# A change to a kernel

A Trainium2 kernel in Tile. Each change is traced through the code before it is run; then its result is given, and at the end why.

## The inputs

The reference program's inputs, by name, type and shape:

~~~text
L0_attn_hidden_states: float32 [4, 256, 512]
L0_attn_Wq: float32 [512, 512]
L0_attn_Wk: float32 [128, 512]
L0_attn_Wv: float32 [128, 512]
L0_attn_Wo: float32 [512, 512]
L0_ffn_w_gate: float32 [8, 170, 64]
L0_ffn_w_up: float32 [8, 170, 64]
L0_ffn_w_down: float32 [8, 64, 170]
L1_attn_Wq: float32 [512, 512]
L1_attn_Wk: float32 [512, 512]
L1_attn_Wv: float32 [512, 512]
L1_attn_Wo: float32 [512, 512]
L1_ffn_qweight: int32 [64, 512]
L1_ffn_qzeros: int32 [4, 64]
L1_ffn_scales: float16 [4, 512]
L1_ffn_g_idx: int32 [512]
L1_ffn_bias: float16 [512]
L2_attn_Wq: float32 [512, 512]
L2_attn_Wk: float32 [512, 128]
L2_attn_Wv: float32 [512, 128]
L2_attn_Wo: float32 [512, 512]
L2_ffn_w1: float32 [1792, 512]
L2_ffn_w1_scale: float32 [14, 4]
L2_ffn_w3: float32 [1792, 512]
L2_ffn_w3_scale: float32 [14, 4]
L2_ffn_w2: float32 [512, 1792]
L2_ffn_w2_scale: float32 [4, 14]
L3_attn_Wq: float32 [512, 512]
L3_attn_Wk: float32 [512, 128]
L3_attn_Wv: float32 [512, 128]
L3_attn_Wo: float32 [512, 512]
L3_ffn_U1: float32 [512, 128]
L3_ffn_V1: float32 [128, 2752]
L3_ffn_U2: float32 [1376, 128]
L3_ffn_V2: float32 [128, 512]
L3_ffn_b1: float32 [2752]
L3_ffn_b2: float32 [512]
~~~

## The kernel

This version passes the check below. Parts that the changes do not touch are left out, as marked.

~~~python
import math
from contextlib import ExitStack
import numpy as np
import concourse.bass as bass
import concourse.tile as tile
from concourse import mybir
from concourse.masks import make_identity
F32 = mybir.dt.float32
F32R = mybir.dt.float32r
BF16 = mybir.dt.bfloat16
F16 = mybir.dt.float16
I32 = mybir.dt.int32
# ... lines 13 to 17 left out
P = 128
D = 512
NB = 4
S = 256
NH = 32
# ... lines 23 to 26 left out
KROWS = 105
# ... lines 28 to 84 left out
def prep(inp):
    f = {k: np.asarray(v) for k, v in inp.items()}
    wall, where = [], {}
    def add(name, arr):
        where[name] = (sum(a.shape[0] for a in wall), arr.shape[0])
        wall.append(np.ascontiguousarray(arr, dtype=arr.dtype))
# ... lines 91 to 129 left out
    wd = f["L0_ffn_w_down"]
# ... lines 131 to 133 left out
        for i, d0, n in segs:
# ... lines 135 to 165 left out
    sd = np.zeros((P, 11, 8), np.float32)
    for t, segs in enumerate(L0_TILES):
        row = 0
        for i, d0, n in segs:
# ... lines 170 to 172 left out
    rowc = np.zeros((9, 2, S), np.float32)
    for j, cut in enumerate(CUTS):
        rowc[j, 0] = (np.arange(S) < cut)
        rowc[j, 1] = np.where(np.arange(S) >= cut, -BIG, 0.0)
    rowc[6:, 1] = 1.0
    a["rowc"] = np.concatenate([np.zeros((96, 512), np.float32), rowc.reshape(9, 512)])
    m32 = np.where(np.arange(32)[None, :] > np.arange(32)[:, None], -BIG, 0.0).astype(np.float32)
    a["m32"] = np.ascontiguousarray(np.tile(m32, (1, 4)))
    a["shq"] = ((np.arange(P) % 8) * 4).astype(np.int32).reshape(P, 1)
    a["shz"] = np.tile((np.arange(8) * 4).astype(np.int32), (4, 64))
    a["gid"] = np.arange(4, dtype=np.float32).reshape(4, 1)
# ... lines 184 to 186 left out
    return a, where
class Builder:
    def __init__(self, ctx, tc, A, where, out, nlayers=4):
        self.tc, self.nc, self.A, self.where, self.out = tc, tc.nc, A, where, out
        self.ctx = ctx
# ... lines 192 to 198 stand in the diff
        self.ps = pool("ps", space=PSUM)
        self.dr = pool("dr", space=DRAM)
    def uid(self, s):
        self.n += 1
        return f"{s}_{self.n}"
    def t(self, tag, shape, dtype, bufs):
        return self.sb.tile(shape, dtype, tag=tag, name=self.uid(tag), bufs=bufs)
    def p(self, tag, bufs, shape=(P, 512), dtype=F32):
# ... lines 207 to 285 stand in the diff
        nc.gpsimd.tensor_tensor(dst[:, 1, :], src, dst[:, 0, :], ALU.subtract)
    def wtile(self):
        return self.t("w", [P, 2, 512], F32R, self.NW)
    def piece(self, name, j, scale=None):
# ... lines 290 to 296 stand in the diff
                st.rearrange("p (a b) -> p a b", a=4),
                st.rearrange("p (a b) -> p a b", a=4),
                scale.unsqueeze(2).broadcast_to([P, 4, 128]),
                ALU.mult,
            )
        w = self.wtile()
        self.split(w, st)
        return w
    def mac(self, out, lw, rw, first, last):
# ... lines 306 to 313 left out
    def norm(self, b, xs):
        nc = self.nc
        mv = self.t("mv", [P, 2, 2], F32, 2)
        for i in range(2):
            st6 = self.t("st6", [P, 6], F32, 2)
            nc.vector.bn_stats(st6, xs[i])
            nc.vector.bn_aggr(mv[:, i, :], st6)
        v = self.t("nv", [P, 2], F32, 2)
        y = self.t("ny", [P, 2], F32, 2)
        z = self.t("nz", [P, 2], F32, 2)
        nc.vector.tensor_scalar(v, mv[:, :, 1], EPS, None, ALU.add)
        yi = y.bitcast(I32)
        nc.vector.tensor_scalar(yi, v.bitcast(I32), 1, None, ALU.logical_shift_right)
        nc.vector.tensor_scalar(yi, yi, -1.0, float(0x5F3759DF), ALU.mult, ALU.add)
        for _ in range(3):
            nc.vector.tensor_tensor(z, y, y, ALU.mult)
            nc.vector.scalar_tensor_tensor(z, z, -0.5, v, ALU.mult, ALU.mult)
            nc.vector.scalar_tensor_tensor(y, z, 1.5, y, ALU.add, ALU.mult)
        xT = self.xT[b // 2]
        for i in range(2):
            xn = self.fwork()
            nc.vector.tensor_scalar(xn, xs[i], mv[:, i, 0:1], y[:, i : i + 1], ALU.subtract, ALU.mult)
            pt = self.mm()
            for kt in range(4):
                nc.tensor.transpose(pt[:, kt * P : (kt + 1) * P], xn[:, kt * P : (kt + 1) * P], self.ident)
            sl = slice((b % 2) * S + i * P, (b % 2) * S + (i + 1) * P)
            pt3 = pt.rearrange("p (k t) -> p k t", k=4)
            nc.scalar.copy(xT[:, 0, :, sl], pt3)
            nc.vector.tensor_tensor(xT[:, 1, :, sl], pt3, xT[:, 0, :, sl], ALU.subtract)
    def xt(self, pair, kt, sl=slice(0, 512)):
        return (self.xT[pair][:, 0, kt, sl], self.xT[pair][:, 1, kt, sl])
    @staticmethod
    def wk(w, kt):
# ... lines 347 to 360 stand in the diff
            t23 = t2.rearrange("p (b s) -> p b s", b=2)
            nc.vector.tensor_tensor(q3, ps3, cos[:, None, :].broadcast_to([P, 2, S]), ALU.mult)
            nc.vector.tensor_tensor(t23[0:64], ps3[64:128], sin[64:128, None, :].broadcast_to([64, 2, S]), ALU.mult)
            nc.vector.tensor_tensor(t23[64:128], ps3[0:64], sin[0:64, None, :].broadcast_to([64, 2, S]), ALU.mult)
            nc.vector.tensor_tensor(q, q, t2, ALU.add)
        nc.scalar.copy(pr[:, 0, :], q)
        nc.gpsimd.tensor_tensor(q, q, pr[:, 0, :], ALU.subtract)
        nc.vector.tensor_copy(pr[:, 1, :], q)
        nc.vector.tensor_tensor(pr[:, 2, :], q, pr[:, 1, :], ALU.subtract)
        for b in range(2):
            nc.sync.dma_start(dst[b], pr[:, :, b * S : (b + 1) * S])
    def project(self, layer, pair, W):
        nc = self.nc
        nk = 4 if layer == 1 else 1
        qd = self.dr.tile([3, P, 2, 4, S], BF16, tag="qd", name=self.uid("qd"), bufs=2)
        kd = self.dr.tile([2, nk, 3, P, S], BF16, tag=f"kd{nk}", name=self.uid("kd"), bufs=2)
        for kind, n in (("k", nk), ("q", 4)):
            for r in range(n):
                ps = self.mm()
                for kt in range(4):
                    self.mac(ps, self.wk(W[kind][r], kt), self.xt(pair, kt), kt == 0, kt == 3)
                if kind == "q":
                    dst = [qd[:, :, b, r, :].rearrange("c p s -> p c s") for b in range(2)]
                else:
                    dst = [kd[b, r].rearrange("c p s -> p c s") for b in range(2)]
                self.parts(layer, ps, dst)
        if layer != 1:
            ps = self.mm()
            for kt in range(4):
                self.mac(ps, self.wk(W["v"][0], kt), self.xt(pair, kt), kt == 0, kt == 3)
            vt = self.fwork()
            nc.scalar.copy(vt, ps)
            for b in (2 * pair, 2 * pair + 1):
# ... lines 394 to 400 stand in the diff
            if layer != 1:
                nc.tensor.transpose(pv[:, 0:P], vt[:, bb * S + kt * P : bb * S + (kt + 1) * P], self.ident)
                pv5 = pv[:, 0:P].rearrange("p (h c d) -> p h c d", h=2, d=16)
                for h in range(2):
                    nc.scalar.copy(V[0][:, kt, h, :, 16 * h : 16 * h + 16], pv5[:, h])
            else:
                tok = slice(bb * S + kt * P, bb * S + (kt + 1) * P)
                for k4 in range(4):
                    w = W["v"][k4]
                    self.mac(pv, self.xt(b // 2, k4, tok), (w[:, 0, :], w[:, 1, :]), k4 == 0, k4 == 3)
                pv5 = pv.rearrange("p (t h c d) -> p t h c d", t=4, h=2, d=16)
                for t in range(4):
                    for h in range(2):
                        nc.scalar.copy(V[t][:, kt, h, :, 16 * h : 16 * h + 16], pv5[:, t, h])
    class Unit:
        pass
    def unit_load(self, layer, b, rh, qd, kd):
        nc = self.nc
        u = self.Unit()
# ... lines 420 to 428 stand in the diff
                        u.K[r][p0 : p0 + 16 * n].rearrange("p g s -> p (g s)"),
                        src[None].broadcast_to([n, 16, 8 * S]),
                    )
        for p0, n in ((0, 3), (48, 2), (80, 1)):
            nc.sync.dma_start(
                u.Q[p0 : p0 + 16 * n],
                qd[0:n, :, bb, 2 * rh : 2 * rh + 2].rearrange("c (d g) r s -> (c d) g r s", g=8),
            )
        return u
    def unit_max(self, u):
        nc = self.nc
        Q, K, causal = u.Q, u.K, u.causal
        m = self.t("m", [P, 2, 16], F32, 2)
        kr0 = KROWS - 3
        for qt in range(2):
            nkey = P if (causal and qt == 0) else S
            nh = 512 // nkey
            for h0 in range(0, 16, nh):
                ps = self.sc()
                for j in range(nh):
                    g, r = divmod(h0 + j, 2)
# ... lines 450 to 456 stand in the diff
                    )
                ps3 = ps.rearrange("p (h k) -> p h k", k=nkey)
                if causal:
                    for i in range(4):
                        k0 = nkey - P + i * 32
# ... lines 462 to 479 left out
        for qt in range(2):
# ... lines 481 to 484 left out
    def unit_values(self, u):
        nc = self.nc
        Q, K, V, causal = u.Q, u.K, u.V, u.causal
# ... lines 488 to 504 left out
        for half in range(2):
# ... lines 506 to 538 left out
            else:
                for tt in range(2):
                    pts = []
                    for c in range(4):
# ... lines 543 to 553 left out
                        yield
                    for kt in range(2):
                        for c in range(4):
                            avmm(
                                c,
                                av[half][:, tt * S : (tt + 1) * S],
                                V[2 * u.rh + tt][:, kt, half, c, :],
                                pts[c][:, kt * S : (kt + 1) * S],
                                kt == 0,
                                kt == 1,
                            )
        num = self.work()
        nc.scalar.copy(num, av[0])
        rc = self.t("rc", [P, 16, 2], F32, 2)
        for half in range(2):
            sums = self.work()
            nc.vector.transpose(sums, av[half])
            d4 = sums.rearrange("p (b h s) -> p b h s", b=16, h=2)
            nc.vector.reciprocal(rc[:, :, half : half + 1], d4[:, :, 1 - half, 0:1])
        nc.vector.copy_predicated(num, self.hmask.broadcast_to([P, 512]), av[1])
        rx = self.work()
        nc.vector.tensor_copy(
            rx.rearrange("p (b h s) -> p b h s", b=16, h=2), rc.unsqueeze(3).broadcast_to([P, 16, 2, 16])
        )
        rt = self.work()
        nc.vector.transpose(rt, rx)
        nc.vector.tensor_tensor(num, num, rt, ALU.mult)
# ... lines 581 to 619 stand in the diff
            w = W["o"][r]
            self.mac(ps, (lhs(r, 0), lhs(r, 1)), (w[:, 0, :], w[:, 1, :]), r == 0, r == 3)
        s_out(qt, ps)
    def gated(self, pg, pu, tscale, bg=None, bu=None):
        nc = self.nc
        th = self.fwork()
        h = self.fwork()
        if bg is None:
            nc.scalar.activation(th, pg, AF.Tanh, scale=tscale)
            nc.vector.scalar_tensor_tensor(h, th, 1.0, pg, ALU.add, ALU.mult)
            nc.vector.tensor_tensor(h, h, pu, ALU.mult)
        else:
            nc.scalar.activation(th, pg, AF.Tanh, scale=tscale, bias=bg[1])
            z = self.fwork()
            nc.scalar.activation(z, pg, AF.Identity, bias=bg[0])
            nc.vector.scalar_tensor_tensor(h, th, 1.0, z, ALU.add, ALU.mult)
            nc.vector.scalar_tensor_tensor(h, pu, bu, h, ALU.add, ALU.mult)
        hs = self.t("hs", [P, 2, 512], F32R, self.NH)
        self.split(hs, h)
        return hs
    def silu_inplace(self, i):
        nc = self.nc
# ... lines 642 to 648 stand in the diff
            for tt in range(4):
                i = pair * 4 + tt
                ps = self.mm()
                n = len(wd)
                for j in range(n):
                    h = hs[pair][j]
                    sl = slice(tt * P, (tt + 1) * P)
                    self.mac(ps, (h[:, 0, sl], h[:, 1, sl]), wd[j], j == 0, j == n - 1)
                if chunk_first:
                    nc.scalar.activation(self.f[i], ps, AF.Copy if isinstance(cf, float) else AF.Identity, scale=cf)
                else:
# ... lines 660 to 665 stand in the diff
        for i in range(q):
            b = a + (n - a) // (q - i)
            out.append(range(a, b))
            a = b
        return out
    def ffn0(self):
        nc, A = self.nc, self.A
        ones = self.c.tile([P, P], F32, tag="ones", name="ones")
        nc.vector.memset(ones, 1.0)
        base = {}
        thr = self.c.tile([P, 3, 3], F32, tag="thr", name="thr")
        acc = self.t("acc3", [P, 6], F32, 1)
        nc.vector.memset(acc, 0.0)
        raw = {}
        for n, name in enumerate(("wg0", "wu0", "wd0s")):
            halves = []
            rows = 64 if n < 2 else P
            for i in range(2 if n < 2 else 1):
                r = self.wtile().bitcast(F32).rearrange("p a b -> p (a b)")[:, :680]
                nc.sync.dma_start(r, A[name][:, i * 680 : i * 680 + 680])
                nc.vector.tensor_reduce(
                    acc[:rows, 2 * n + i : 2 * n + i + 1], r[:rows], AX.X, ALU.add, apply_absolute_value=True
                )
                halves.append(r)
            pt = self.mm()
            nc.vector.tensor_tensor(acc[:, 2 * n : 2 * n + 1], acc[:, 2 * n : 2 * n + 1], acc[:, 2 * n + 1 : 2 * n + 2], ALU.add)
            nc.tensor.matmul(pt[:, 0:1], ones, acc[:, 2 * n : 2 * n + 1], start=True, stop=True)
            nc.vector.tensor_scalar(thr[:, n, 0:1], pt[:, 0:1], 1.0 / 87040.0, None, ALU.mult)
            nc.vector.tensor_scalar(thr[:, n, 1:2], thr[:, n, 0:1], 0.5, None, ALU.mult)
            nc.vector.tensor_scalar(thr[:, n, 2:3], thr[:, n, 0:1], -0.5, None, ALU.mult)
            if n < 2:
                for r in halves:
                    for c0 in (0, 340):
                        a = self.fwork()[:, :340]
                        rr = r[:, c0 : c0 + 340]
                        nc.vector.tensor_scalar(a, rr, thr[:, n, 2:3], None, ALU.is_lt)
                        nc.vector.scalar_tensor_tensor(rr, rr, thr[:, n, 1:2], a, ALU.is_gt, ALU.subtract)
                base[n] = [r.rearrange("p (j o) -> p j o", o=170) for r in halves]
        cf = self.c.tile([P, 1], F32, tag="cf0", name="cf0")
        nc.vector.tensor_tensor(cf, thr[:, 0, 0:1], thr[:, 1, 0:1], ALU.mult)
        nc.vector.scalar_tensor_tensor(cf, cf, 0.25, thr[:, 2, 0:1], ALU.mult, ALU.mult)
        chunks = self.chunks(11, self.CH)
        for ci, ch in enumerate(chunks):
            wd, hs = [], [[], []]
            for t in ch:
                w = self.wtile()
                for n in range(2):
                    wv = w[:, n, :].rearrange("p (k m) -> p k m", k=4)
                    row = 0
                    for k, d0, cnt in L0_TILES[t]:
                        for kt in range(4):
                            jj = (2 * kt) ^ k
                            nc.scalar.activation(
                                wv[:, kt, row : row + cnt],
                                base[n][jj // 4][:, jj % 4, d0 : d0 + cnt],
                                AF.Identity,
                                scale=self.sgn[:, kt * 8 + k : kt * 8 + k + 1],
# ... lines 723 to 729 stand in the diff
                    st3, st3, self.sgn[:, 32 + t * 8 : 40 + t * 8].unsqueeze(2).broadcast_to([P, 8, 64]), ALU.mult
                )
                a = self.fwork()
                nc.vector.tensor_scalar(a, st, thr[:, 2, 2:3], None, ALU.is_lt)
                if len(wd) % 2 == 0:
                    wd2 = self.wtile()
                d = wd2[:, len(wd) % 2, :]
                nc.vector.scalar_tensor_tensor(d, st, thr[:, 2, 1:2], a, ALU.is_gt, ALU.subtract)
                wd.append((d[:nrow],))
                for pair in range(2):
                    pg, pu = self.mm(), self.mm()
                    for kt in range(4):
                        self.mac(pg[:nrow], (w[:, 0, kt * P : kt * P + nrow],), self.xt(pair, kt), kt == 0, kt == 3)
                    for kt in range(4):
                        self.mac(pu[:nrow], (w[:, 1, kt * P : kt * P + nrow],), self.xt(pair, kt), kt == 0, kt == 3)
                    th = self.fwork()
                    h = self.fwork()
                    nc.scalar.activation(th[:nrow], pg[:nrow], AF.Tanh, scale=thr[:nrow, 0, 1:2])
                    nc.vector.scalar_tensor_tensor(h[:nrow], th[:nrow], 1.0, pg[:nrow], ALU.add, ALU.mult)
                    nc.vector.tensor_tensor(h[:nrow], h[:nrow], pu[:nrow], ALU.mult)
# ... lines 750 to 761 stand in the diff
        zii = zi.bitcast(I32)[:4]
        nc.vector.tensor_tensor(
            zii.rearrange("p (a b) -> p a b", b=8),
            qz.unsqueeze(2).broadcast_to([4, 64, 8]),
            shzi[:4].rearrange("p (a b) -> p a b", b=8),
# ... lines 767 to 773 stand in the diff
        nc.vector.tensor_copy(zs[:, 1, :], s16)
        gi = self.fwork().bitcast(I32)[:4]
        nc.sync.dma_start(gi, A["gi"].broadcast_to([4, 512]))
        gf = self.fwork()[:4]
        gn = self.fwork()[:4]
        nc.vector.tensor_copy(gf, gi)
        nc.vector.tensor_scalar(gn, gf, 0.0, 4.0, ALU.is_lt, ALU.mult)
        nc.vector.tensor_tensor(gf, gf, gn, ALU.add)
# ... lines 782 to 799 stand in the diff
            )
            nc.vector.tensor_tensor(qii, qii, shq.broadcast_to([P, 512]), ALU.logical_shift_right)
            nc.vector.tensor_scalar(qii, qii, 15, None, ALU.bitwise_and)
            pz, psc = self.mm(), self.mm()
            nc.tensor.matmul(pz, oh[:, kt * P : (kt + 1) * P], zs[:, 0, :], start=True, stop=True)
            nc.tensor.matmul(psc, oh[:, kt * P : (kt + 1) * P], zs[:, 1, :], start=True, stop=True)
            qf = self.fwork()
            nc.vector.tensor_copy(qf, qii)
            nc.vector.tensor_tensor(qf, qf, pz, ALU.subtract)
            w16 = self.fwork().bitcast(F16)[:, :512]
            nc.vector.tensor_tensor(w16, qf, psc, ALU.mult)
            if kt % 2 == 0:
                w2 = self.wtile()
            w = w2[:, kt % 2, :]
            nc.vector.tensor_copy(w, w16)
            ws.append(w)
        for i in range(8):
# ... lines 817 to 825 stand in the diff
        nc.sync.dma_start(
            sc.rearrange("p a b c -> p (a b c)"),
            A["s2"].rearrange("a b c -> (a b c)")[None, :].broadcast_to([P, 168]),
        )
        chunks = self.chunks(14, self.CH)
        for ci, ch in enumerate(chunks):
            hs, wd = [[], []], []
            for ft in ch:
                w1 = self.piece("w13", 2 * ft, sc[:, 0, ft, :])
                w3 = self.piece("w13", 2 * ft + 1, sc[:, 1, ft, :])
                for pair in range(2):
                    pg, pu = self.mm(), self.mm()
                    for kt in range(4):
                        self.mac(pg, self.wk(w1, kt), self.xt(pair, kt), kt == 0, kt == 3)
# ... lines 840 to 864 stand in the diff
        ztt = self.wtile().bitcast(F32)
        zt = [ztt[:, i, :] for i in range(2)]
        chunks = self.chunks(11, self.CH)
        chunks = [range(0, 2), range(2, 4), range(4, 6), range(6, 8), range(8, 10), range(10, 11)]
        for ci, ch in enumerate(chunks):
            hs = [[], []]
            for ft in ch:
                if ft % 2 == 0:
                    v1 = self.piece("fv1", ft // 2)
                o = (ft % 2) * 2
                for pair in range(2):
                    pg, pu = self.mm(), self.mm()
                    self.mac(pg, self.wk(v1, o), pr[pair], True, True)
                    self.mac(pu, self.wk(v1, o + 1), pr[pair], True, True)
# ... lines 879 to 884 stand in the diff
                ps = self.mm()
                for j, ft in enumerate(ch):
                    h = hs[pair][j]
                    self.mac(ps, self.wk(u2, ft % 4), (h[:, 0, :], h[:, 1, :]), j == 0, j == len(ch) - 1)
                if ci == 0:
                    nc.scalar.copy(zt[pair], ps)
                else:
                    nc.vector.tensor_tensor(zt[pair], ps, zt[pair], ALU.add)
        v2 = self.piece("fv2", 0)
        for pair in range(2):
            z = self.t("at", [P, 2, 512], F32R, 2)
            self.split(z, zt[pair])
            for tt in range(4):
                i = pair * 4 + tt
# ... lines 899 to 959 stand in the diff
    arrays, where = prep(inputs)
    nc = _bacc.Bacc("TRN2", target_bir_lowering=False, num_devices=1)
    A, feed = {}, {}
    for k, v in arrays.items():
        v = np.ascontiguousarray(v)
        feed[f"in_{k}_dram"] = v
        A[k] = nc.dram_tensor(f"in_{k}_dram", v.shape, mybir.dt.from_np(v.dtype), kind="ExternalInput").ap()
    out = nc.dram_tensor("out_0_dram", (1024, 512), F32, kind="ExternalOutput").ap()
    with tile.TileContext(nc) as tc, ExitStack() as ctx:
        Builder(ctx, tc, A, where, out).run()
    r = _run(nc, [feed], core_ids=[0])
    return r.results[0]["out_0_dram"].reshape(4, 256, 512)
~~~

## The check

Each version is built for the chip and then run in the instruction-level simulator with its race detector on. The run must end, and the outputs must be finite and agree with the reference within bounds. A version can fail by a data race, a semaphore race, a deadlock, NaN or inf, wrong values, a read of memory that it has not written, or a refusal by the build. The simulator fills memory that was never written with NaN and refuses most reads of bytes that still belong to an earlier tile. Tile gives a tile its slot at its first write; tiles of one tag take their slots in the order in which the code first writes them, while other ready work may be reordered; a deadlock over slots is found when the kernel is built. The race detector takes semaphore waits and drains, with what follows from them, as order. Queue order serves between TensorE's matmuls and transposes, except in the row-tile case below; on another engine it does not order a compute instruction's write after an earlier compute instruction's read, whatever the distance. It also counts as data races, when nothing orders them, two engines on one PSUM bank and 32-partition quadrant, reads included; two matmuls from different row tiles of one tiling mode into one bank and quadrant; and two Pool instructions in which different Q7 cores both read or both write the same 16 partitions, the cores being counted from each operand's start partition. A wait on an engine's compute instruction covers its earlier compute instructions. Most reads of SBUF or PSUM bytes last written under another tensor's name are refused, padding included.

## Change 1, to the kernel above

~~~diff
--- before.py
+++ after.py
@@ -192,7 +192,9 @@
         self.nl = nlayers
         self.n = 0
         self.nu = 0
-        self.NW, self.NP, self.NWK, self.NH, self.CH, self.NFK, self.NX, self.NAT = 10, 6, 4, 5, 2, 4, 2, 2
+        self.NW, self.NP, self.NWK, self.NH, self.CH, self.NFK, self.NX, self.NAT = 9, 6, 4, 4, 2, 4, 3, 2
+        self.NST, self.NPR = 2, 2
+        self.PORTION = [[14] * 5, [8] * 5, [15] * 5, [6] * 5]
         pool = lambda name, bufs=1, **k: ctx.enter_context(tc.tile_pool(name=name, bufs=bufs, **k))
         self.c = pool("const")
         self.sb = pool("sb")
@@ -207,79 +209,54 @@
         return self.ps.tile(list(shape), dtype, tag=tag, name=self.uid(tag), bufs=bufs)
     def work(self):
         return self.t("wk", [P, 512], F32, self.NWK)
-    def xtile(self):
-        return self.t("xw", [P, 2, D], F32, self.NX)
     def fwork(self):
         return self.t("fk", [P, 512], F32, self.NFK)
     def sc(self):
         return self.p("sc", 3)
     def mm(self):
         return self.p("mm", 3)
+    def ct(self, name, shape, dtype=F32):
+        return self.c.tile(shape, dtype, tag=name, name=name)
     def consts(self):
-        nc, c, A = self.nc, self.c, self.A
-        def ct(name, shape, dtype=F32):
-            return c.tile(shape, dtype, tag=name, name=name)
-        self.xd = [A["x"]] + [self.dr.tile([1024, D], F32, tag=f"xd{i}", name=f"xd{i}", bufs=1) for i in range(3)]
-        self.sd = [self.dr.tile([1024, D], F32, tag=f"sd{i}", name=f"sd{i}", bufs=1) for i in range(4)]
+        nc, A, ct = self.nc, self.A, self.ct
         self.ident = ct("ident", [P, P])
         make_identity(nc, self.ident)
         self.identb = ct("identb", [P, P], BF16)
         nc.vector.tensor_copy(self.identb, self.ident)
-        self.rope = ct("rope", [P, 4, S])
-        nc.sync.dma_start(self.rope, A["rope"])
+        self.rope = ct("rope", [P, 2, S])
         self.m32 = ct("m32", [32, 128], BF16)
-        st = self.t("st", [P, 512], F32, 2)
+        st = self.t("st", [P, 512], F32, self.NST)
         nc.sync.dma_start(st[:32, :128], A["m32"])
         nc.vector.tensor_copy(self.m32, st[:32, :128])
         self.hmask = ct("hmask", [P, 1], I32)
         nc.sync.dma_start(self.hmask, A["hmask"])
-        rowc = self.t("st", [P, 512], F32, 2)
+        rowc = self.t("st", [P, 512], F32, self.NST)
         nc.sync.dma_start(rowc[:KROWS, :], A["rowc"])
-        self.NQ = 2
-        self.Q = [ct(f"Q{i}", [P, 8, 2, S], BF16) for i in range(self.NQ)]
-        self.Kc = [ct(f"K{i}", [P, 8, S], BF16) for i in range(2)]
-        self.Vc = [ct(f"V{i}", [P, 2, 2, 4, 32], F32) for i in range(4)]
-        for i in range(self.NQ):
+        self.kc = [self.dr.tile([9, 8 * S], BF16, tag=f"kc{i}", name=f"kc{i}", bufs=1) for i in range(2)]
+        for i in range(2):
+            r = self.t("K", [P, 8, S], BF16, 4)
+            if i == 1:
+                nc.vector.memset(rowc[96:102, S:], 0.0)
+            nc.vector.tensor_copy(r[96:105], rowc[96:105, None, S:].broadcast_to([9, 8, S]))
+            nc.sync.dma_start(self.kc[i], r[96:105].rearrange("p g s -> p (g s)"))
+        self.Q = [ct(f"Q{i}", [P, 8, 2, S], BF16) for i in range(2)]
+        for q in self.Q:
             nc.vector.tensor_copy(
-                self.Q[i][96:105].rearrange("p g r s -> p (g r) s"),
-                rowc[96:105, None, 0:S].broadcast_to([9, 16, S]),
+                q[96:105].rearrange("p g r s -> p (g r) s"), rowc[96:105, None, 0:S].broadcast_to([9, 16, S])
             )
-        for v in self.Vc:
+        self.Vs = [ct(f"V{i}", [P, 2, 2, 4, 32], F32) for i in range(8)]
+        for v in self.Vs:
             nc.gpsimd.memset(v, 1.0)
-        self.krows(self.Kc, True, rowc)
         self.sgn = ct("sgn", [P, 120])
         nc.sync.dma_start(self.sgn, A["sgn"])
-        self.epsz = ct("epsz", [P, 1])
-        nc.vector.memset(self.epsz, 0.0)
-    def krows(self, tiles, causal, rowc=None):
-        nc = self.nc
-        if rowc is None:
-            rowc = self.t("st", [P, 512], F32, 2)
-            nc.sync.dma_start(rowc[:KROWS, :], self.A["rowc"])
-        if not causal:
-            nc.vector.memset(rowc[96:102, S:], 0.0)
-        for k in tiles:
-            nc.vector.tensor_copy(k[96:105], rowc[96:105, None, S:].broadcast_to([9, 8, S]))
-    def kv(self, layer):
-        nc = self.nc
-        if layer != 1:
-            if layer == 2:
-                self.krows(self.Kc, True)
-            self.K = lambda b, rh: [self.Kc[b % 2]] * 2
-            self.V = lambda b: [self.Vc[b]] * 4
-            return
-        ex = [self.t("hs", [P, 2, 512], F32R, self.NH) for _ in range(4)]
-        k2 = [e.bitcast(BF16).rearrange("p a (g s) -> p (a g) s", s=S) for e in ex[:2]]
-        v2 = []
-        for e in ex[2:]:
-            e = e.bitcast(F32)
-            nc.gpsimd.memset(e, 1.0)
-            v2 += [e[:, a, :].rearrange("p (k h c d) -> p k h c d", k=2, h=2, c=4) for a in range(2)]
-        self.krows(self.Kc + k2, False)
-        ks = [self.Kc, k2]
-        vs = [self.Vc, v2]
-        self.K = lambda b, rh: ks[rh]
-        self.V = lambda b: vs[b % 2]
+    def ktile(self, causal):
+        k = self.t("K", [P, 8, S], BF16, 4)
+        self.nc.sync.dma_start(k[96:105].rearrange("p g s -> p (g s)"), self.kc[0 if causal else 1])
+        return k
+    def V(self, layer, b):
+        if layer == 1:
+            return self.Vs[4 * (b % 2) : 4 * (b % 2) + 4]
+        return [self.Vs[(b + 4) % 8 if layer == 2 else b]] * 4
     def split(self, dst, src):
         nc = self.nc
         nc.scalar.copy(dst[:, 0, :], src)
@@ -290,7 +267,7 @@
         nc = self.nc
         i0, n = self.where[name]
         assert j < n
-        st = self.t("st", [P, 512], F32, 2)
+        st = self.t("st", [P, 512], F32, self.NST)
         nc.sync.dma_start(st, self.A["wall"][i0 + j])
         if scale is not None:
             nc.vector.tensor_tensor(
@@ -347,14 +324,13 @@
         return (w[:, 0, kt * P : (kt + 1) * P], w[:, 1, kt * P : (kt + 1) * P])
     def parts(self, layer, ps, dst):
         nc = self.nc
-        pr = self.t("pr", [P, 3, 512], BF16, 2)
+        pr = self.t("pr", [P, 3, 512], BF16, self.NPR)
         q = self.fwork()
         if layer == 1:
             nc.scalar.copy(q, ps)
         else:
-            ti = 2 if layer == 2 else 0
-            cos = self.rope[:, ti, :]
-            sin = self.rope[:, ti + 1, :]
+            cos = self.rope[:, 0, :]
+            sin = self.rope[:, 1, :]
             ps3 = ps.rearrange("p (b s) -> p b s", b=2)
             q3 = q.rearrange("p (b s) -> p b s", b=2)
             t2 = self.fwork()
@@ -394,7 +370,7 @@
                 self.values(layer, b, W, vt)
         return qd, kd
     def values(self, layer, b, W, vt):
-        nc, V = self.nc, self.V(b)
+        nc, V = self.nc, self.V(layer, b)
         bb = b % 2
         for kt in range(2):
             pv = self.sc()
@@ -420,9 +396,14 @@
         u.layer, u.b, u.rh, u.causal = layer, b, rh, layer != 1
         bb = b % 2
         self.nu += 1
-        u.Q, u.K, u.V = self.Q[self.nu % self.NQ], self.K(b, rh), self.V(b)
-        if rh == 0 or not u.causal:
-            for r in range(1 if u.causal else 2):
+        u.Q, u.V = self.Q[self.nu % 2], self.V(layer, b)
+        if rh == 1 and u.causal:
+            u.K = self.lastK
+        else:
+            n = 1 if u.causal else 2
+            u.K = [self.ktile(u.causal) for _ in range(n)] * (3 - n)
+            self.lastK = u.K
+            for r in range(n):
                 for p0, part, n in ((0, 0, 3), (48, 1, 2), (80, 2, 1)):
                     src = kd[bb, 0 if u.causal else 2 * rh + r, part].rearrange("(d g) s -> d (g s)", g=8)
                     nc.sync.dma_start(
@@ -450,7 +431,7 @@
                     nc.tensor.matmul(
                         ps[:, j * nkey : (j + 1) * nkey],
                         Q[0:kr0, g, r, qt * P : (qt + 1) * P],
-                        K[r][0:kr0, g, 0:nkey],
+                        K[r % len(K)][0:kr0, g, 0:nkey],
                         start=True,
                         stop=not causal,
                         skip_group_check=True,
@@ -581,39 +562,6 @@
         u.at = self.t("at", [P, 2, 512], F32R, self.NAT)
         self.split(u.at, num)
         yield
-    def attention(self, layer, units, W, s_out, between):
-        def both(ga, gb):
-            a = b = True
-            while a or b:
-                if b:
-                    b = next(gb, 0) is None
-                if a:
-                    a = next(ga, 0) is None
-        live = {}
-        def load(n):
-            if n < len(units):
-                b, rh = units[n]
-                if n in between:
-                    between[n]()
-                live[n] = self.unit_load(layer, b, rh, *self.scratch[b // 2])
-        load(0)
-        load(1)
-        for _ in self.unit_max(live[0]):
-            pass
-        for n in range(len(units)):
-            b, rh = units[n]
-            nxt = self.unit_max(live[n + 1]) if n + 1 < len(units) else iter(())
-            both(nxt, self.unit_values(live[n]))
-            load(n + 2)
-            if rh == 1:
-                att = [live[n - 1].at, live[n].at]
-                for qt in range(2):
-                    self.oproj(
-                        W,
-                        qt,
-                        lambda r, hl: att[r // 2][:, hl, (r % 2) * S + qt * P : (r % 2) * S + (qt + 1) * P],
-                        lambda q, ps: s_out(b, q, ps),
-                    )
     def oproj(self, W, qt, lhs, s_out):
         ps = self.sc()
         for r in range(4):
@@ -642,7 +590,6 @@
         th = self.fwork()
         nc.scalar.activation(th, self.f[i], AF.Tanh)
         nc.vector.scalar_tensor_tensor(self.f[i], th, 1.0, self.f[i], ALU.add, ALU.mult)
-        self.combine(i)
     def down(self, hs, wd, chunk_first, chunk_last, cf):
         nc = self.nc
         for pair in range(2):
@@ -660,6 +607,7 @@
                     nc.vector.scalar_tensor_tensor(self.f[i], ps, cf, self.f[i], ALU.mult, ALU.add)
                 if chunk_last:
                     self.silu_inplace(i)
+                yield
     def chunks(self, n, k):
         q = -(-n // k)
         out, a = [], 0
@@ -723,7 +671,7 @@
                             )
                         row += cnt
                     nrow = row
-                st = self.t("st", [P, 512], F32, 2)
+                st = self.t("st", [P, 512], F32, self.NST)
                 nc.sync.dma_start(st, A["wd0"][t])
                 st3 = st.rearrange("p (k o) -> p k o", k=8)
                 nc.vector.tensor_tensor(
@@ -750,12 +698,13 @@
                     h2 = self.t("hs", [P, 2, 512], F32R, self.NH)
                     self.split(h2[:nrow], h[:nrow])
                     hs[pair].append(h2[:nrow])
-            self.down(hs, wd, ci == 0, ci == len(chunks) - 1, cf)
+                    yield
+            yield from self.down(hs, wd, ci == 0, ci == len(chunks) - 1, cf)
     def ffn1(self):
         nc, A = self.nc, self.A
         qz = self.fwork().bitcast(I32)[:4, :64]
         nc.sync.dma_start(qz, A["qz"])
-        shz = self.t("st", [P, 512], F32, 2)
+        shz = self.t("st", [P, 512], F32, self.NST)
         shzi = shz.bitcast(I32)
         nc.sync.dma_start(shzi[:4], A["shz"])
         zi = self.fwork()
@@ -767,7 +716,7 @@
             ALU.logical_shift_right,
         )
         nc.vector.tensor_scalar(zii, zii, 15, None, ALU.bitwise_and)
-        zs = self.wtile()[:4]
+        zs = self.t("hs", [P, 2, 512], F32R, self.NH)[:4]
         nc.vector.tensor_scalar(zs[:, 0, :], zii, 1.0, None, ALU.add)
         s16 = self.fwork().bitcast(F16)[:4, :512]
         nc.sync.dma_start(s16, A["sc1"])
@@ -782,18 +731,18 @@
         nc.vector.tensor_scalar(gf, gf, 0.0, 3.0, ALU.max, ALU.min)
         gid = self.t("gid", [4, 1], F32, 1)
         nc.sync.dma_start(gid, A["gid"])
-        ohb = self.wtile()
+        ohb = self.t("hs", [P, 2, 512], F32R, self.NH)
         oh = ohb[:4, 0, :]
         nc.vector.tensor_scalar(oh, gf, gid, None, ALU.is_equal)
         shq = self.t("shq", [P, 1], I32, 1)
         nc.sync.dma_start(shq, A["shq"])
-        bias = self.wtile().bitcast(F32)[:, 1, :]
+        bias = self.fwork()
         b16 = self.fwork().bitcast(F16)[:, :512]
         nc.sync.dma_start(b16, A["bias1"].broadcast_to([P, 512]))
-        nc.vector.tensor_copy(bias, b16)
+        nc.vector.tensor_scalar(bias, b16, 0.5, None, ALU.mult)
         ws = []
         for kt in range(4):
-            qi = self.t("st", [P, 512], F32, 2)
+            qi = self.t("st", [P, 512], F32, self.NST)
             qii = qi.bitcast(I32)
             nc.sync.dma_start(
                 qii, A["qw"][kt * 16 : kt * 16 + 16, None, :].broadcast_to([16, 8, 512])
@@ -817,9 +766,9 @@
             ps = self.mm()
             for kt in range(4):
                 self.mac(ps, self.xt(i // 4, kt, slice((i % 4) * P, (i % 4 + 1) * P)), (ws[kt],), kt == 0, kt == 3)
-            nc.vector.tensor_tensor(self.f[i], ps, bias, ALU.add)
-            nc.gpsimd.tensor_scalar(self.f[i], self.f[i], 0.5, None, ALU.mult)
+            nc.vector.scalar_tensor_tensor(self.f[i], ps, 0.5, bias, ALU.mult, ALU.add)
             self.silu_inplace(i)
+            yield
     def ffn2(self):
         nc, A = self.nc, self.A
         sc = self.c.tile([P, 3, 14, 4], F32, tag="s2", name="s2")
@@ -840,25 +789,27 @@
                     for kt in range(4):
                         self.mac(pu, self.wk(w3, kt), self.xt(pair, kt), kt == 0, kt == 3)
                     hs[pair].append(self.gated(pg, pu, 0.5))
+                    yield
             for ft in ch:
                 w2 = self.piece("w2", ft, sc[:, 2, ft, :])
                 wd.append((w2[:, 0, :], w2[:, 1, :]))
-            self.down(hs, wd, ci == 0, ci == len(chunks) - 1, 0.25)
+            yield from self.down(hs, wd, ci == 0, ci == len(chunks) - 1, 0.25)
     def ffn3(self):
         nc, A = self.nc, self.A
         b1 = self.c.tile([P, 2, 12], F32, tag="b1", name="b1")
         nc.sync.dma_start(b1.rearrange("p a b -> p (a b)"), A["b1"])
         b1h = self.c.tile([P, 12], F32, tag="b1h", name="b1h")
         nc.vector.tensor_scalar(b1h, b1[:, 0, :], 0.5, None, ALU.mult)
-        b2 = self.wtile().bitcast(F32)[:, 0, :]
+        b2 = self.fwork()
         nc.sync.dma_start(b2, A["b2"].broadcast_to([P, 512]))
+        nc.gpsimd.tensor_scalar(b2, b2, 0.5, None, ALU.mult)
         u1 = self.piece("fu1", 0)
         pr = []
         for pair in range(2):
             ps = self.mm()
             for kt in range(4):
                 self.mac(ps, self.wk(u1, kt), self.xt(pair, kt), kt == 0, kt == 3)
-            t = self.t("hs", [P, 2, 512], F32R, self.NH)
+            t = self.wtile()
             nc.scalar.copy(t[:, 0, :], ps)
             nc.vector.tensor_tensor(t[:, 1, :], ps, t[:, 0, :], ALU.subtract)
             pr.append((t[:, 0, :], t[:, 1, :]))
@@ -879,6 +830,7 @@
                     hs[pair].append(
                         self.gated(pg, pu, 0.5, (b1[:, 0, ft : ft + 1], b1h[:, ft : ft + 1]), b1[:, 1, ft : ft + 1])
                     )
+                    yield
             if ci % 2 == 0:
                 u2 = self.piece("fu2", ci // 2)
             for pair in range(2):
@@ -899,61 +851,117 @@
                 ps = self.mm()
                 sl = slice(tt * P, (tt + 1) * P)
                 self.mac(ps, (z[:, 0, sl], z[:, 1, sl]), (v2[:, 0, :], v2[:, 1, :]), True, True)
-                nc.vector.scalar_tensor_tensor(self.f[i], ps, 0.5, b2, ALU.mult, ALU.add)
-                nc.gpsimd.tensor_scalar(self.f[i], self.f[i], 0.5, None, ALU.mult)
+                nc.vector.scalar_tensor_tensor(self.f[i], ps, 0.25, b2, ALU.mult, ALU.add)
                 self.silu_inplace(i)
+                yield
+    def xtile(self):
+        return self.t("xw", [P, D], F32, self.NX)
     def run(self):
         nc = self.nc
+        self.xd = [self.A["x"]] + [
+            self.dr.tile([1024, D], F32, tag=f"xd{i}", name=f"xd{i}", bufs=1) for i in range(3)
+        ]
+        self.sd = [self.dr.tile([1024, D], F32, tag=f"sd{i}", name=f"sd{i}", bufs=1) for i in range(4)]
         self.consts()
-        self.xT = [self.c.tile([P, 2, 4, 512], F32R, tag=f"xT{i}", name=f"xT{i}") for i in range(2)]
-        self.f = [self.c.tile([P, 512], F32, tag=f"f{i}", name=f"f{i}") for i in range(8)]
-        last = self.nl - 1
+        self.xT = [self.ct(f"xT{i}", [P, 2, 4, 512], F32R) for i in range(2)]
+        self.f = [self.ct(f"f{i}", [P, 512]) for i in range(8)]
+        nl, last = self.nl, self.nl - 1
         for b in range(4):
             xs = []
             for i in range(2):
-                xw = self.xtile()[:, 0, :]
+                xw = self.xtile()
                 nc.sync.dma_start(xw, self.xd[0][(2 * b + i) * P : (2 * b + i + 1) * P, :])
                 xs.append(xw)
             self.norm(b, xs)
-        for l in range(self.nl):
-            self.xs = {}
-            def s_out(b, qt, ps):
-                i = 2 * b + qt
+        Ws = [{} for _ in range(nl)]
+        scratch = {}
+        self.xs = {}
+        ready = [False] * nl
+        def load(l, kind):
+            n = self.where[f"{kind}{l}"][1]
+            Ws[l][kind] = [self.piece(f"{kind}{l}", j) for j in range(n)]
+        def proj(l, pair):
+            if pair == 0 and l != 1:
+                nc.sync.dma_start(self.rope, self.A["rope"][:, 2:4] if l == 2 else self.A["rope"][:, 0:2])
+            if pair == 0 or l == 1:
+                for kind in "kqv" if l != 1 else "kq":
+                    load(l, kind)
+            if l == 1 and pair == 0:
+                load(l, "v")
+            scratch[l, pair] = self.project(l, pair, Ws[l])
+        def combine(l, i, ps=None):
+            xw = self.xtile()
+            rows = slice(i * P, (i + 1) * P)
+            nc.sync.dma_start(xw, self.xd[l][rows, :])
+            t = self.fwork()
+            if ps is None:
+                nc.sync.dma_start(t, self.sd[l][rows, :])
+                nc.gpsimd.tensor_tensor(t, t, self.f[i], ALU.mult)
+            else:
+                nc.vector.tensor_tensor(t, ps, self.f[i], ALU.mult)
+            nc.gpsimd.tensor_tensor(xw, xw, t, ALU.add)
+            dst = self.out if l == last else self.xd[l + 1]
+            nc.sync.dma_start(dst[rows, :], xw)
+            self.xs[i] = xw
+            if l < last and i % 2 == 1:
+                self.norm(i // 2, [self.xs[i - 1], self.xs[i]])
+        def s_out(l, i, ps):
+            if ready[l]:
+                combine(l, i, ps)
+            else:
                 t = self.work()
                 nc.scalar.copy(t, ps)
                 nc.sync.dma_start(self.sd[l][i * P : (i + 1) * P, :], t)
-            def combine(i):
-                xw = self.xtile()
-                nc.sync.dma_start(xw[:, 0, :], self.xd[l][i * P : (i + 1) * P, :])
-                nc.sync.dma_start(xw[:, 1, :], self.sd[l][i * P : (i + 1) * P, :])
-                nc.gpsimd.tensor_tensor(xw[:, 1, :], xw[:, 1, :], self.f[i], ALU.mult)
-                nc.gpsimd.tensor_tensor(xw[:, 0, :], xw[:, 0, :], xw[:, 1, :], ALU.add)
-                dst = self.out if l == last else self.xd[l + 1]
-                nc.sync.dma_start(dst[i * P : (i + 1) * P, :], xw[:, 0, :])
-                self.xs[i] = xw[:, 0, :]
-                if l < last and i % 2 == 1:
-                    self.norm(i // 2, [self.xs[i - 1], self.xs[i]])
-            self.combine = combine
-            self.kv(l)
-            W = {}
-            self.scratch = [None, None]
-            def proj(pair):
-                if pair == 0 or l == 1:
-                    for kind in "kqv" if l != 1 else "kq":
-                        n = self.where[f"{kind}{l}"][1]
-                        W[kind] = [self.piece(f"{kind}{l}", j) for j in range(n)]
-                self.scratch[pair] = self.project(l, pair, W)
-                if pair == 0:
-                    for kind in "vo" if l == 1 else "o":
-                        W[kind] = [self.piece(f"{kind}{l}", j) for j in range(4)]
-            def vals(b):
-                if l == 1:
-                    self.values(l, b, W, None)
-            proj(0)
-            vals(0)
-            between = {2: lambda: (proj(1), vals(1)), 4: lambda: vals(2), 6: lambda: vals(3)}
-            self.attention(l, [(b, rh) for b in range(4) for rh in range(2)], W, s_out, between)
-            (self.ffn0, self.ffn1, self.ffn2, self.ffn3)[l]()
+        def both(ga, gb):
+            a = b = True
+            while a or b:
+                if b:
+                    b = next(gb, 0) is None
+                if a:
+                    a = next(ga, 0) is None
+        units = [(l, b, rh) for l in range(nl) for b in range(4) for rh in range(2)]
+        live = {}
+        def load_unit(n):
+            if n < len(units):
+                l, b, rh = units[n]
+                live[n] = self.unit_load(l, b, rh, *scratch[l, b // 2])
+        ffn = None
+        proj(0, 0)
+        load_unit(0)
+        load_unit(1)
+        for _ in self.unit_max(live[0]):
+            pass
+        for n, (l, b, rh) in enumerate(units):
+            k = n % 8
+            nxt = self.unit_max(live[n + 1]) if n + 1 < len(units) else iter(())
+            if l == 1 and rh == 0:
+                self.values(1, b, Ws[1], None)
+            both(nxt, self.unit_values(live[n]))
+            if k == 0:
+                proj(l, 1)
+                load(l, "o")
+                ffn = (self.ffn0, self.ffn1, self.ffn2, self.ffn3)[l]()
+            if k < 5:
+                for _ in range(self.PORTION[l][k]):
+                    next(ffn, None)
+            if k == 5:
+                for _ in ffn:
+                    pass
+                ready[l] = True
+                for i in range(4):
+                    combine(l, i)
+            if rh == 1:
+                att = [live[n - 1].at, live[n].at]
+                for qt in range(2):
+                    self.oproj(
+                        Ws[l],
+                        qt,
+                        lambda r, hl: att[r // 2][:, hl, (r % 2) * S + qt * P : (r % 2) * S + (qt + 1) * P],
+                        lambda q, ps: s_out(l, 2 * b + q, ps),
+                    )
+            if k == 6 and l < last:
+                proj(l + 1, 0)
+            load_unit(n + 2)
 def kernel(**inputs):
     import concourse.bacc as _bacc
     from concourse.bass_utils import run_bass_kernel_spmd as _run
~~~

### Trace

1. The diff, hunk by hunk.
- Constants: `NW` 10→9 (tag `w`), `NH` 5→4 (`hs`), `NX` 2→3 (`xw`, now [P, D]), new `NST`, `NPR`, `PORTION`.
- `consts`: half-size `rope`; DRAM rows `kc`; eight static `Vs`; K tiles become tag `K` with 4 bufs.
- `krows` and `kv` go; `ktile` and `V(layer, b)` come.
- `unit_max`: `K[r % len(K)]`.
- `attention` goes. `silu_inplace` no longer calls `combine`. `down` and the four ffns become generators.
- `ffn1`: `zs`, `ohb` move to `hs`, `bias` to `fk`; `ffn3`: `b2` to `fk`, `pr` to `w`.
- `run`: one sequence of 32 units; ffn portions are placed between units; `combine` may read PSUM directly.

2. Names and writers first. K rows: DMAs cover 0..47 (`(0, 0, 3)`), 48..79, 80..95, and `ktile` fills 96..104 from `kc`. Score matmuls use up to `KROWS`=105, so every row read is written. `kc` is written in `consts` from `r[96:105]`. In `unit_load` the inner `n` shadows the outer one; is the tile loop cut? `range(n)` is already evaluated, and `self.lastK` is already set. That closes.

3. `rope`: `proj(0,0)` loads `A["rope"][:, 0:2]` before `project`. Layer 2 rewrites it with `2:4` and layer 3 restores it; Tile tracks these overwrites of one named tile. `parts` reads planes 0 and 1. Closed.

4. V: layer 0 uses `Vs[b]`. Layer 1 uses `Vs[4*(b%2) : ...+4]`, layer 2 `(b+4) % 8`, layer 3 `Vs[b]`. All were memset to 1.0, and `values` rewrites only the 16-column data blocks at `16*h`. The sum columns stay 1. Closed.

5. Tag `K`, 4 slots: layer 1 takes two per unit. `load_unit(n + 2)` follows `unit_values(live[n])`, so units n+1 and n+2 hold 4. A crossing from layer 0 to 1 holds at most 1+2 at first. Closed.

6. Tag `xw`, 3 slots: `combine` holds `xs[i-1]` and `xs[i]` until `norm`. That is two live, and a third may start. Closed.

7. Portion count for layer 0: `chunks(11, 2)` has q = 6. The sizes are 11//6 = 1, then 10//5 = 2 five times. Yields: 11 tiles × 2 pairs = 22, plus 6 chunks × 8 = 48, total 70 = 14×5. ffn0 is therefore spread over k = 0..4, while attention of the same layer is still in progress.

8. Tag `w`, 9 slots, layer 0. `proj(0, 0)` loads k (1), q (4), v (1): 6 tiles. At k = 0 `proj(l, 1)` is their last reader, so they are released. Next `load(l, "o")` writes the o pieces. `oproj` runs `for r in range(4)` with `W["o"][r]`, so 4 pieces are held. Their last readers are the `oproj` calls at k = 7, `if rh == 1`.

9. ffn0 starts after that. `r = self.wtile().bitcast(F32)` runs twice for `wg0` and twice for `wu0`, kept in `base[n]` and read by each chunk's `nc.scalar.activation(wv..., base[n][jj // 4]...)`. That makes 4 more until the last chunk. `wd0s` takes a fifth, released after its `tensor_reduce`. At that moment 4 + 4 + 1 = 9: it fits. Afterwards 8 are held and 1 is free.

10. Chunk 0 (tile 0 only). `w = self.wtile()` takes slot 9. `wd2 = self.wtile()` needs a tenth. Does this already lock? The `mac` calls for `pg` and `pu` read `w` and `xT`, not `wd2`, so they may run ahead. `fk`: `a` is held 1, `th` and `h` 2, leaving one for the next pair. `hs`: two tiles of 4. So w is read out, released, and `wd2` takes the slot. `down` has n = 1, reads `hs` and `wd2`, then releases them. Chunk 0 gets through.

11. Chunk 1 (tiles 1 and 2). `w(1)` takes slot 9, is consumed and released; `wd2` takes it, with half 0 written for tile 1. For tile 2, `len(wd)` is 1, so `wd2` is kept and half 1 will hold tile 2. `w(2)` needs a slot: o 4 + base 4 + `wd2` 1 = 9, none free. `wd2` is released only after `down`, whose group runs j = 0 and j = 1 and reads `hs[pair][1]`. That tile comes from `pg`, `pu` of `w(2)`. So `w(2)` waits for `wd2`, and `wd2` waits for `w(2)`.

12. Can o or base leave early by reordering? Base is needed by `w(2)` itself and by later chunks. The o pieces need every `oproj` of layer 0 to have read them. Attention does not read the ffn, so units might be scheduled ahead. At k = 5, `ready[l] = True`, so `s_out` for b = 2 calls `combine(l, i, ps)`, whose `tensor_tensor(t, ps, self.f[i], ALU.mult)` needs `f[i]` from the finished ffn. Those two `sc` tiles are held. `sc()` has 3 buffers.

13. At k = 7, b = 3: `oproj` qt = 0 takes the third `sc` slot, and its `combine` also needs `f`. qt = 1 needs a fourth `sc` tile and cannot be given one. It reads all four o pieces (`r` in 0..3). So no o piece can be released before ffn0 has finished, in any order. The unprinted lines of `unit_max` and `unit_values` can only add demand here, not release o.

14. Is the count at odds with the version before? There ffn0 ran after `attention` had ended, so o was no longer held: base 4 + w + wd2 = 6 fit in 10. Now the o pieces overlap ffn0, and the need is 4 + 4 + 1 + 1 = 10 against `NW` = 9. The difference is explained by the overlap.

15. Remaining places. Layer 1: v 4 (to n with b = 3) + o 4 + two `w2` tiles in `ffn1` is also 10 unless values run early. Layer 3: o 4 + `pr` 2 + `ztt` 1 + v1 + u2 is 9, which fits. `scalar_tensor_tensor(self.f[i], ps, 0.5, bias, ...)` has one PSUM input, as the Trainium skill's PSUM page permits for VectorE. `nc.gpsimd.tensor_scalar(b2, ...)` touches SBUF only. The space change: Vs +8 KiB, K +8 KiB, w −4, hs −4, xw −2, rope −2, a growth near 4 KiB with an unprinted total.

16. Weighing: the cycle of step 11 is met in layer 0 chunk 1, and step 13 shuts the only way out by reordering, so it holds on every schedule. It is a slot deadlock, which is found when the kernel is built, before any simulated access. A space refusal is merely possible. The forecast is a deadlock over tag `w`.

Verdict before the run: it deadlocks (chance of passing: 5 in 100).

### Result

The version deadlocked.

~~~text
DeadlockException: Deadlock detected!
Tile xw_689_3405 (needed by I-3406, InstDMACopy from kernel.py::895) is waiting for a slot of tag 'xw' of pool 'sb' (bufs=3); all of that tag's slots are held by xw_673_3344, xw_675_3351, xw_687_3398.
Tile w_248_1259 (needed by I-1260, InstActivation from kernel.py::666) is waiting for a slot of tag 'w' of pool 'sb' (bufs=9); all of that tag's slots are held by w_188_1008, w_190_1013, w_192_1018, w_194_1023, w_196_1031, w_197_1034, w_203_1055, w_204_1058, w_237_1205.
Tile st_408_2041 (needed by I-2042, InstDMACopy from kernel.py::675) is waiting for a slot of tag 'st' of pool 'sb' (bufs=2); all of that tag's slots are held by st_320_1607, st_334_1675.
Tile K_888_4256 (needed by I-4257, InstDMACopy from kernel.py::254) is waiting for a slot of tag 'K' of pool 'sb' (bufs=4); all of that tag's slots are held by K_623_3120, K_816_3987, K_817_3989, K_887_4254.
If the tiles on a line above must be live at the same time, raise bufs= for their tag or give some of them another tag.
  line 976, in kernel: with tile.TileContext(nc) as tc, ExitStack() as ctx:
~~~

## Trying a fix

Step 11 found it: `w_248` is `w(2)`, and the nine holders are `o` 4, `base` 4 and `wd2` `w_237`. `NW` must be 10, which also covers step 15's layer 1 and `o` 4 plus six pieces at `k == 6`. `NX` 2 and `NST` 1 repay 4 KiB.

~~~diff
--- before.py
+++ after.py
@@ -193,6 +193,6 @@
         self.n = 0
         self.nu = 0
-        self.NW, self.NP, self.NWK, self.NH, self.CH, self.NFK, self.NX, self.NAT = 9, 6, 4, 4, 2, 4, 3, 2
-        self.NST, self.NPR = 2, 2
+        self.NW, self.NP, self.NWK, self.NH, self.CH, self.NFK, self.NX, self.NAT = 10, 6, 4, 4, 2, 4, 2, 2
+        self.NST, self.NPR = 1, 2
         self.PORTION = [[14] * 5, [8] * 5, [15] * 5, [6] * 5]
         pool = lambda name, bufs=1, **k: ctx.enter_context(tc.tile_pool(name=name, bufs=bufs, **k))
~~~

Ten slots cover each printed peak of held `w` tiles: ffn0 10, ffn1 10, the two later layer crossings 10, ffn3 9. Layer 1's k and q pieces drain as `project` reads them. `norm` needs two `xw`, and each `st` is read out before the next. Space equals the failing version's: 4 KiB added, 2 + 2 removed. That total is not known to fit, since left-out tiles count too, and a hidden fault may follow. Passing is likelier than not. Chance of passing: 66 in 100.

The patched version passed the check.

The pass confirms that ten `w` slots, two `xw` and one `st` suffice and fit the space; no count was tried alone, and the patched version was not run on a chip. It cures the fault and gives up the change's third `xw` and one `st` buffer. "`NW` must be 10" holds only while the code keeps its other tiles as they are. Holding fewer `w` tiles in `ffn0` alone would not do: at `k == 6` of layers 1 and 2 the four o pieces are held with the next layer's pieces. The piece counts are left out, but `project` indexes one k, four q and one v piece there, so those are at least six.

## Why change 1 failed

The deciding rule comes from the message and from Tile's slot ordering: once all slots of a tag are held, a tile gets one only when an earlier tile of that tag is released, so tiles that each other's last readers need must fit the tag's bufs together. Before the change every `oproj` call of layer 0 came in the code before `ffn0`'s first tile, and `s_out` only copied its result to DRAM. No `oproj` of layer 0 needed `self.f`, so the o pieces could be released whatever `ffn0` held.

On a chip. The build stops while the instructions are being ordered, so no program exists and nothing reaches a chip.

The trace in hindsight. Step 11 decided it, with step 13 closing the escape. Recounted and sound: 70 yields, 9 at the `wd0s` load, and growth of 8 + 8 − 4 − 4 − 2 − 2 = 4 KiB.

Step 13 leans partly on the left-out lines of `unit_max` and `unit_values`, and says so. One detail of it is off: at k = 7 the `sc` tiles of `unit_max(live[8])` come in the code before those of the b = 3 `oproj`, and they need layer 1's projection and so `self.f[i]`. The b = 3 `oproj` for qt = 0 therefore cannot take the third `sc` slot either, and the conclusion only gets stronger.

Step 14 says that o was no longer held when `ffn0` ran. That is only the order of the code, as ready work may be reordered; what kept the version before safe is that its `oproj` calls of layer 0 did not wait for `ffn0`.

Steps 5 and 6 closed `K` and `xw`. The message lists both, but the pass bears those steps out: the patched version leaves the `K` bufs at 4 and even cuts `NX` to 2.

Step 15's layer 1 doubt, v 4 + o 4 + two `w2` = 10, is not settled by the failing run, and the patched version has 10 slots for it. Step 15 leaves out another place: at k = 6 of layers 1 and 2, `proj(l + 1, 0)` loads the next layer's k, q and v while the four o pieces are still held. With the one k, four q and one v piece that `project` indexes, and that `proj(l + 1, 1)` reads again, that is at least 10 as well.

To carry over. When a phase is moved to overlap another, add up per tag every tile still live from both phases, including weights held until the last use. Then check whether those holders can finish without the waiting phase, and repeat the sum at every crossing to the next layer.
